# A change to a kernel

A Trainium2 kernel in raw Bass. Each change is traced through the code before it is run; then its result is given, and at the end why.

## The inputs

From the reference program:

~~~python
kernel_name = 'mk_hybrid_d1_jaxref_r8_d9f480'
~~~

The reference program's inputs, by name, type and shape:

~~~text
L0_attn_a_x: float32 [1, 2048, 128]
L0_attn_a_W_Q: float32 [128, 128]
L0_attn_a_W_K: float32 [128, 128]
L0_attn_a_W_V: float32 [128, 128]
L0_attn_a_W_O: float32 [128, 128]
L0_attn_b_w_qkv: float32 [384, 128]
L0_attn_b_w_out: float32 [128, 128]
L0_ffn_W_r: float32 [128, 128]
L0_ffn_W_k: float32 [128, 128]
L0_ffn_W_v: float32 [128, 128]
L0_ffn_mu_r: float32 [128]
L0_ffn_mu_k: float32 [128]
~~~

## The kernel

This version passes the check below. Parts that the changes do not touch are left out, as marked.

~~~python
from contextlib import ExitStack
import numpy as np
import concourse.bass as bass
# ... lines 4 to 14 stand in the diff
H = 16
HD = D // H
TILES = T // P
CH = 512
# ... lines 19 to 42 stand in the diff
            return ctx.enter_context(nc.sbuf_tensor(name, shape, dt))
# ... lines 44 to 56 stand in the diff
        w = sb("w", [P, N_W], F32)
        cs = sb("cs", [P, N_C], F32)
        cb = sb("cb", [P, N_B], BF16)
        stats = sb("stats", [P, NCH, TPC, 6], F32)
        mv = sb("mv", [P, NCH, TPC, 2], F32)
        veps = sb("veps", [P, NCH, TPC], F32)
        rstd = sb("rstd", [P, NCH, TPC], F32)
# ... lines 64 to 118 stand in the diff
        bq_psum, bk_psum, bv_psum, rot_parts_q, rot_parts_k, bv_ready, rot_ready, rot_last, feat_act, feat_ready, qft_psum, qft_ready, kv_psum, kv_ready = sems(
            "bq_psum bk_psum bv_psum rot_parts_q rot_parts_k bv_ready rot_ready rot_last feat_act feat_ready qft_psum qft_ready kv_psum kv_ready")
        n_psum, n_ready, nt_psum, nt_ready, y2_psum, y2_added = sems("n_psum n_ready nt_psum nt_ready y2_psum y2_added")
        ident = cs[:, C_ID:C_ID + P]
        block = ctx.enter_context(nc.Block())
        def kbs(c):
            return TPC * (c + 1)
# ... lines 126 to 134 left out
        def probs_slot(i):
            if i % 4 == 1:
                return x[:, :, :].rearrange("p t d -> p (t d)").rearrange("p (h q) -> p h q", h=4)
            k = (0, 0, 1, 2)[i % 4]
            return probs[:, k * 4 * CH:(k + 1) * 4 * CH].rearrange("p (h q) -> p h q", h=4)
        def at_least(eng, s, count):
            if count > 0:
                eng.wait_ge(s, count)
        def cols(n):
            return slice(CH * n, CH * (n + 1))
        def tiles(n):
            return slice(TPC * n, TPC * (n + 1))
        def ln_apply(engine, waits, l, n, dst):
            waits.wait_ge(ln_rstd[l], n + 1)
            for j in range(TPC):
                ins = engine.tensor_scalar(dst[:, P * j:P * (j + 1)], x[:, TPC * n + j, :], negmean[:, n, j:j + 1],
                                           rstd[:, n, j:j + 1], ALU.add, ALU.mult)
            ins.then_inc(xh_ready[l] if l != LN1 else ln1_ready[n], 1)
        def each(*stages):
            for stage in stages:
                for n in range(NCH):
                    stage(n)
# ... lines 157 to 163 left out
        def trail(first, second):
            for n in range(NCH + 1):
                if n < NCH:
                    first(n)
                if n:
                    second(n - 1)
        def low(n):
            return n
        def high(n):
            return 4 + n
        def key_blocks(c):
            full = [(kb, 0) for kb in range(TPC * c)]
            diagonal = [(TPC * c + j, P * j) for j in range(TPC)]
            if not full:
# ... lines 178 to 245 stand in the diff
            od = out.rearrange("(t p) d -> p t d", p=P)
            for n in range(NCH):
                sp.wait_ge(f_added, NCH + n + 1)
                sp.dma_start(od[:, tiles(n), :], x[:, tiles(n), :]).then_inc(stored, 16)
            sp.wait_ge(stored, 16 * NCH)
        @block.gpsimd
        def _(pool):
            nc.gpsimd.memset(neghalf[:], -0.5).then_inc(pool_ready, 1)
            nc.gpsimd.memset(vaug[:], 1.0).then_inc(pool_ready, 1)
# ... lines 255 to 258 left out
            def shift_of(l, n):
                rstd_of(l, n)
                pool.wait_ge(ln_rstd[l], n + 1)
                nc.gpsimd.tensor_tensor(shift_by[:, n], negmean[:, n], rstd[:, n], ALU.mult).then_inc(ln_shift[l], 1)
            def shift(f, n):
                pool.wait_ge(xt_ready[(LN2, LN4)[f]], n + 1)
                nc.gpsimd.tensor_scalar(prev_r[:, cols(n)], xt_f[:, cols(n)], omu[:, 0:1], 0.0, ALU.mult, ALU.add).then_inc(shifted, 1)
            def turned_qk(n):
# ... lines 267 to 283 stand in the diff
                turned_qk(n)
            each(lambda n: shift_of(LN4, n), lambda n: shift(1, n))
        @block.scalar
        def _(act):
            act.wait_ge(pool_ready, 1)
            nc.scalar.activation(warm[:, 0:1], neghalf[:, 0:1], ACT.Exp).then_inc(exp_done, 3)
# ... lines 290 to 315 stand in the diff
                    slot = probs_slot(i)
                    for u in range(2):
                        n = 2 * i + u
                        if u == 0:
                            act.wait_ge(pv_done, k0 + (i + 1))
                        act.wait_ge(s_done, k0 * 2 + n + 1)
                        b = 2 * score_buffer(c, n)
# ... lines 323 to 329 stand in the diff
                for j in range(TPC):
                    t = TPC * n + j
                    ins = nc.scalar.activation(xh[:, P * t:P * (t + 1)], x[:, t, :], ACT.Identity,
                                               bias=shift_by[:, n, j:j + 1], scale=rstd[:, n, j:j + 1])
                ins.then_inc(xh_ready[l], 1)
            def load_table(f):
                nc.scalar.activation(warm[:, 0:1], neghalf[:, 0:1], f)
            def relu(f, n):
                act.wait_ge(fk_psum, NCH * f + n + 1)
                nc.scalar.activation(relu_k[:, cols(n)], ps[:, high(n), :], ACT.Relu).then_inc(relu_ready, 1)
            def gate(f, n):
                act.wait_ge(fr_psum, NCH * f + n + 1)
                nc.scalar.activation(gate_r[:, cols(n)], ps[:, low(n), :], ACT.Sigmoid).then_inc(gate_ready, 1)
# ... lines 343 to 374 left out
        def _(dve):
            steps = [0]
            def then(ins):
                steps[0] += 1
                ins.then_inc(dve_step, 1)
                dve.wait_ge(dve_step, steps[0])
            def ln_stats(l, n):
# ... lines 382 to 384 left out
                for j in range(TPC):
                    dve.wait_ge(dve_step, steps[0] - TPC + 1 + j)
                    ins = nc.vector.bn_aggr(mv[:, n, j, :], stats[:, n, j, :])
                then(ins)
                nc.vector.tensor_scalar(negmean[:, n], mv[:, n, :, 0], -1.0, None, ALU.mult)
                nc.vector.tensor_scalar(veps[:, n], mv[:, n, :, 1], EPS, None, ALU.add).then_inc(ln_var[l], 1)
            def ln1_stats(n):
                dve.wait_ge(x_loaded[n], 16)
                ln_stats(LN1, n)
# ... lines 394 to 468 stand in the diff
                        continue
                    slot = probs_slot(i)[:, :, w0:w0 + P]
                    dve.wait_ge(exp_done, k0 * 2 + (3 + 2 * (i + 1)))
                    nc.vector.tensor_tensor(slot, slot, cs[:, C_TRI:C_TRI + P].unsqueeze(1).broadcast_to([P, 4, P]),
# ... lines 473 to 491 stand in the diff
            nc.vector.tensor_scalar(w_mu[:, 1], w[:, W_KK:W_KK + D], omu[:, 1:2], None, ALU.mult).then_inc(mu_ready, 1)
            normalize(NCH, 0)
            def add_y(n):
                dve.wait_ge(x_again[n], 16)
                dve.wait_ge(y_psum, n + 1)
                nc.vector.tensor_tensor(x[:, tiles(n), :], ps[:, high(n), :].rearrange("p (t d) -> p t d", t=TPC), x[:, tiles(n), :],
                                        ALU.add).then_inc(y_added, 1)
                dve.wait_ge(y_added, n + 1)
                ln_stats(LN2, n)
            def mix_r(f, n):
                dve.wait_ge(shifted, NCH * f + n + 1)
                nc.vector.scalar_tensor_tensor(mix_rt[:, cols(n)], xt_f[:, 1 + CH * n:1 + CH * (n + 1)], w[:, MU_R:MU_R + 1],
                                               prev_r[:, cols(n)], ALU.mult, ALU.add).then_inc(mixed, 1)
# ... lines 505 to 567 left out
        def _(pe):
            def turn(src, bank, done):
                for j in range(TPC):
                    ins = nc.tensor.transpose(ps[:, bank, P * j:P * (j + 1)], src[:, P * j:P * (j + 1)], ident)
                ins.then_inc(done, 1)
            def natural(bank, src, c0):
                for j in range(TPC):
                    ins = nc.tensor.matmul(ps[:, bank, P * j:P * (j + 1)], src[:, P * j:P * (j + 1)], w[:, c0:c0 + D],
                                           start=True, stop=True)
                return ins
            def turn_ln1(n):
                pe.wait_ge(ln1_ready[n], 1)
                at_least(pe, xt_ready[LN1], n)
                turn(xh_a[:, cols(n)], 0, xt_psum[LN1])
# ... lines 582 to 678 stand in the diff
            def group(c, g, nxt):
                for i in range(2, kbs(c)):
                    score(c, g, i, 0)
                    weigh(c, g, i - 2)
# ... lines 683 to 689 stand in the diff
                        score(*nxt, j, 0)
                    weigh(c, g, kbs(c) - 2 + j)
# ... lines 692 to 708 stand in the diff
            def turn_att(n):
                stage((o_norm, G * (n + 1) + 2), (exp_done, 3 + 2 * kbs_before(NCH)))
                for j in range(TPC):
                    for g in range(G):
                        a = P * (1 + G * n + g) + 32 * j
                        ins = nc.tensor.matmul(ps[32 * g:32 * (g + 1), low(n), P * j:P * (j + 1)], att[:, a:a + 32], ident,
                                               start=True, stop=True)
                ins.then_inc(att_psum, 1)
            def project(n):
                stage((att_ready, n + 1), (o_norm, G * NCH + 2) if n == NCH - 1 else (ot_ready, G * NCH + 1))
                natural(high(n), att_t[:, cols(n)], W_O).then_inc(y_psum, 1)
# ... lines 720 to 722 left out
            def mix_k_in(f, n):
                stage((xt_ready[(LN2, LN4)[f]], n + 1), ((y_added, y2_added)[f], n + 1))
                pe.wait_ge(mu_ready, 1)
                for i in range(2):
                    ins = nc.tensor.matmul(ps[:, high(n), :], w_mu[:, i], xt_f[:, CH * n + 1 - i:CH * (n + 1) + 1 - i],
                                           start=(i == 0), stop=(i == 1))
                ins.then_inc(fk_psum, 1)
            def mix_r_in(f, n):
                stage((mixed, NCH * f + n + 1), (xt_ready[(LN2, LN4)[f]], n + 1))
                ins = natural(low(n), mix_rt[:, cols(n)], W_R)
# ... lines 733 to 803 left out
            keep_clock(4, low(NCH - 1))
            in_turn(but_first(turn_ln4), lambda n: mix_k_in(1, n), lambda n: mix_rv(1, n))
# ... lines 806 to 818 stand in the diff
    ang = np.arange(T, dtype=f)[:, None] * inv[None, :]
    cos, sin = np.cos(ang), np.sin(ang)
    cos, sin = np.concatenate([cos, cos], 1), np.concatenate([-sin, sin], 1)
    for base, tab, s in ((C_CQ, cos, HD ** -0.5), (C_SQ, sin, HD ** -0.5), (C_CK, cos, 1.0), (C_SK, sin, 1.0)):
        c[:, base:base + TILES * HD] = (tab * f(s)).reshape(TILES, P, HD).transpose(1, 0, 2).reshape(P, -1)
# ... lines 824 to 855 stand in the diff
        + [np.asarray(L0_ffn_mu_r)[:, None], np.asarray(L0_ffn_mu_k)[:, None]], axis=1)
    consts, consts_b, krows, qrows = constants()
# ... lines 858 to 867 left out
~~~

## The check

Each version is built for the chip and then run in the instruction-level simulator with its race detector on. The run must end, and the outputs must be finite and agree with the reference within bounds. A version can fail by a data race, a semaphore race, a deadlock, NaN or inf, wrong values, a read of memory that it has not written, or a refusal by the build. The simulator fills memory that was never written with NaN and refuses most reads of bytes that still belong to an earlier tile.

## Change 1, to the kernel above

~~~diff
--- before.py
+++ after.py
@@ -4,11 +4,11 @@
 from concourse import mybir
 F32 = mybir.dt.float32
 BF16 = mybir.dt.bfloat16
+F32R = mybir.dt.float32r
 I32 = mybir.dt.int32
 ALU = mybir.AluOpType
 ACT = mybir.ActivationFunctionType
 AX = mybir.AxisListType
-RMAX = bass.bass_isa.ReduceOp.max
 P = 128
 T = 2048
 D = 128
@@ -19,24 +19,28 @@
 NCH = T // CH
 TPC = CH // P
 G = H // 4
+PAIRS = H // 2
 EPS = 1e-5
-PARTS = 3
-PAIR_ROWS = PARTS * PARTS * HD
-POS_ROWS = 12
-SHIFT_ROW = 96
-ROWS = SHIFT_ROW + PARTS
-CONST_ROWS = ROWS - PAIR_ROWS
-SHIFT = 32.0
+HALVES = 2
+PROD_ROWS = HALVES * HALVES * HD
+POS_ROWS = 4
+SHIFT_ROW = PROD_ROWS + POS_ROWS
+ROWS = SHIFT_ROW + HALVES
+CONST_ROWS = ROWS - PROD_ROWS
+SIDE = 64
 BOUND = 30.0
+SHIFT = -32.0
 V1 = HD + 1
 WARM_UP = 2
 W_Q, W_K, W_V, W_O, W_R, W_KK, W_VV, W_QKV, W_OUT, MU_R, MU_K = (
     0, 128, 256, 384, 512, 640, 768, 896, 1280, 1408, 1409)
 N_W = 1410
-C_ID, C_TRI, C_BLK, C_HM, C_CQ, C_SQ, C_CK, C_SK = 0, 128, 256, 384, 400, 528, 656, 784
-N_C = 912
-B_ID, B_TRI, B_HN = 0, 128, 256
-N_B = 288
+W_FIRST = W_O
+C_ID, C_SAME, C_TRI, C_BLK, C_HM, C_CQ, C_SQ, C_CK, C_SK = 0, 128, 256, 384, 512, 528, 656, 784, 912
+N_C = 1040
+C_FIRST = C_TRI
+B_ID, B_TRI = 0, 128
+N_B = 256
 def program(nc, x_in, w_in, c_in, cb_in, krow_in, qrow_in, out):
     with ExitStack() as ctx:
         def sb(name, shape, dt):
@@ -44,13 +48,9 @@
         def sem(name):
             return ctx.enter_context(nc.semaphore(name))
         ps = ctx.enter_context(nc.psum_tensor("ps", [P, 8, CH], F32))
-        kk = sb("kk", [P, H * T], BF16)
-        qq = sb("qq", [P, H * T], BF16)
         probs = sb("probs", [P, 3 * 4 * CH], F32)
         x = sb("x", [P, TILES, D], F32)
         vaug = sb("vaug", [P, TILES, H * V1], F32)
-        vgrp_area = sb("vgrp_area", [P, 2 * CH], F32)
-        vgrp = vgrp_area[:, 0:TILES * 4 * V1].rearrange("p (t v) -> p t v", t=TILES)
         ot = sb("ot", [P, CH], F32)
         o_inv = sb("o_inv", [P, 4 * TPC], F32)
         att = sb("att", [P, (1 + NCH * G) * TPC * 4 * HD], F32)
@@ -64,55 +64,61 @@
         negmean = sb("negmean", [P, NCH, TPC], F32)
         shift_by = sb("shift_by", [P, NCH, TPC], F32)
         neghalf = sb("neghalf", [P, TPC], F32)
-        norms = sb("norms", [P, 2], F32)
-        norms_all = sb("norms_all", [P, 2], F32)
+        gram = sb("gram", [P, 3, P], F32)
+        fourth = sb("fourth", [P, 1], F32)
+        largest = sb("largest", [1, 1], F32)
         flag = sb("flag", [1, 1], I32)
         warm = sb("warm", [P, 2], F32)
         negmax = sb("negmax", [P, H * TILES], F32)
-        nmp = sb("nmp", [P, 2, PARTS, P], BF16)
         omu = sb("omu", [P, 2], F32)
         rden = sb("rden", [P, TILES * H], F32)
+        parts_last = sb("parts_last", [P, 2, HALVES, CH], F32)
+        with ExitStack() as rows:
+            def row_tensor(name):
+                return rows.enter_context(nc.sbuf_tensor(name, [P, PAIRS, CH], F32R))
+            qr = [row_tensor(f"qr{n}") for n in range(NCH)]
+            kr = [row_tensor(f"kr{n}") for n in range(NCH - 1)]
+            with nc.sbuf_tensor("parts_mid", [P, 2, 2, HALVES, CH], F32) as parts_mid:
+                pass
+            kr.append(row_tensor(f"kr{NCH - 1}"))
+        parts = [probs[:, 2 * T:3 * T].rearrange("p (s i t) -> p s i t", s=2, i=HALVES), parts_mid[:, 0], parts_mid[:, 1], parts_last]
+        scr = sb("scr", [P, 16 * T], F32)
         xt_a = probs[:, 0:T]
         xh_a = probs[:, T:2 * T]
-        res = probs[:, 2 * T:3 * T].rearrange("p (b s n) -> p b s n", b=2, s=2)
-        sq = vgrp_area[:, 0:2 * CH].bitcast(BF16).rearrange("p (b s n) -> p b s n", b=2, s=2)
-        qparts, kparts = (a[:, H * CH * (NCH - 1):][:, 0:NCH * PARTS * CH].rearrange("p (n j t) -> p n j t", n=NCH, j=PARTS)
-                          for a in (qq, kk))
-        kk32 = kk[:, :].bitcast(F32)
-        qq32 = qq[:, :].bitcast(F32)
-        area = [kk32[:, T * i:T * (i + 1)] for i in range(8)] + [qq32[:, T * i:T * (i + 1)] for i in range(5)]
+        area = [scr[:, T * i:T * (i + 1)] for i in range(13)]
         (att_t, xh, prev_r, prev_k, mix_rt, mix_k, relu_k, kact, gate_r, spare, xt_b, q_tmp, qft) = area
         k_rot, k_exp, k_relu, k_feat = gate_r, spare, relu_k, kact
         q_rot, q_exp, q_relu, q_feat = prev_r, prev_k, mix_rt, mix_k
         heads_out = mix_k
         k_tmp = att_t
-        xt_f = qq32[:, 5 * T:6 * T + 1]
-        vb = qq32[:, 6 * T + 8:6 * T + 8 + TILES * (D + 1)].rearrange("p (t n) -> p t n", t=TILES)
-        kvb = qq32[:, 7 * T + CH:7 * T + CH + D + H]
-        w_mu = qq32[:, 7 * T + 2 * CH:7 * T + 2 * CH + 2 * D].rearrange("p (i n) -> p i n", i=2)
-        nmt = probs[:, 0:4 * P].rearrange("p (a b q) -> p a b q", a=2, b=2)
-        qs = nc.dram_tensor("qs", [NCH, PARTS, HD, H, CH], BF16, kind="Internal").ap()
-        ks = nc.dram_tensor("ks", [NCH, PARTS, HD, H, CH], BF16, kind="Internal").ap()
-        ms = nc.dram_tensor("ms", [2, P, PARTS, P], BF16, kind="Internal").ap()
+        xt_f = scr[:, 13 * T:14 * T + 1]
+        vb = scr[:, 14 * T + 8:14 * T + 8 + TILES * (D + 1)].rearrange("p (t n) -> p t n", t=TILES)
+        kvb = scr[:, 15 * T + CH:15 * T + CH + D + H]
+        w_mu = scr[:, 15 * T + 2 * CH:15 * T + 2 * CH + 2 * D].rearrange("p (i n) -> p i n", i=2)
+        nmt = probs[:, 0:2 * P].rearrange("p (a q) -> p a q", a=2)
+        nmp = probs[:, 2 * P:6 * P].rearrange("p (a i q) -> p a i q", a=2, i=HALVES)
+        kc = nc.dram_tensor("kc", [NCH, 2, CONST_ROWS, PAIRS, CH], F32, kind="Internal").ap()
+        qc = nc.dram_tensor("qc", [NCH, 2, CONST_ROWS, PAIRS, CH], F32, kind="Internal").ap()
+        ms = nc.dram_tensor("ms", [2, P, HALVES, P], F32, kind="Internal").ap()
         def sems(names):
             return [sem(s) for s in names.split()]
         x_loaded = [sem(f"x_loaded{n}") for n in range(NCH)]
         x_again = [sem(f"x_again{n}") for n in range(NCH)]
-        qk_loaded = [sem(f"qk_loaded{n}") for n in range(NCH)]
+        rows_loaded = [sem(f"rows_loaded{n}") for n in range(NCH)]
+        const_copied = [sem(f"const_copied{n}") for n in range(NCH)]
         const_loaded = [sem(f"const_loaded{n}") for n in range(NCH)]
-        first_loaded = sem("first_loaded")
-        w_loaded, c_loaded, cb_loaded, stored = sems("w_loaded c_loaded cb_loaded stored")
-        parts_out = [sem(f"parts_out{n}") for n in range(NCH)]
+        w_loaded, w_rest, c_loaded, c_rest, cb_loaded, stored = sems("w_loaded w_rest c_loaded c_rest cb_loaded stored")
         ln1_ready = [sem(f"ln1_ready{n}") for n in range(NCH)]
         pool_ready, dve_step = sems("pool_ready dve_step")
         ln_var, ln_rstd, ln_shift, xh_ready, xt_psum, xt_ready = (
             [sem(f"{s}{i}") for i in range(4)] for s in ("ln_var", "ln_rstd", "ln_shift", "xh_ready", "xt_psum", "xt_ready"))
-        qk_psum, v_psum, hi_ready, res_ready, mid_ready, parts_ready, v_ready = sems(
-            "qk_psum v_psum hi_ready res_ready mid_ready parts_ready v_ready")
-        norm_psum, squares, bound_ready, all_max, flag_ready, g_scores, g_max, g_turned, g_parts, g_stored, g_rows, g_step = sems(
-            "norm_psum squares bound_ready all_max flag_ready g_scores g_max g_turned g_parts g_stored g_rows g_step")
-        s_done, exp_done, mask_done, pv_done, v_staged, ot_ready, o_turned, o_recip, o_norm = sems(
-            "s_done exp_done mask_done pv_done v_staged ot_ready o_turned o_recip o_norm")
+        qk_psum, v_psum, hi_ready, parts_ready, v_ready = sems("qk_psum v_psum hi_ready parts_ready v_ready")
+        gram_psum, gram_ready, turns_psum, fourth_ready, bound_psum, flag_ready = sems(
+            "gram_psum gram_ready turns_psum fourth_ready bound_psum flag_ready")
+        g_scores, g_max, g_turned, g_parts, g_stored, g_rows, g_step = sems(
+            "g_scores g_max g_turned g_parts g_stored g_rows g_step")
+        s_done, exp_done, mask_done, pv_done, ot_ready, o_turned, o_recip, o_norm = sems(
+            "s_done exp_done mask_done pv_done ot_ready o_turned o_recip o_norm")
         att_psum, att_ready, y_psum, y_added = sems("att_psum att_ready y_psum y_added")
         mu_ready, shifted, mixed, fk_psum, fr_psum, relu_ready, gate_ready, kact_ready, fv_psum, f_added = sems(
             "mu_ready shifted mixed fk_psum fr_psum relu_ready gate_ready kact_ready fv_psum f_added")
@@ -178,68 +184,67 @@
                 return diagonal
             order = [b for pair in zip(full[:TPC - 1], diagonal) for b in pair]
             return order + diagonal[TPC - 1:] + full[TPC - 1:]
-        def first_part(c):
-            return kbs(c) // 2
-        def runs(c, part):
-            order, half = [kb for kb, _ in key_blocks(c)], first_part(c)
-            found = []
-            for kb in sorted((order[:half], order[half:])[part]):
-                if found and found[-1][1] == kb:
-                    found[-1][1] = kb + 1
-                else:
-                    found.append([kb, kb + 1])
-            return found
         def masked(c, i):
             return sum(kb >= TPC * c for kb, _ in key_blocks(c)[:i + 1])
         LN1, LN2, LN3, LN4 = range(4)
-        QK_LOADS = 16 * (PARTS + 1)
-        CONST_LOADS = 16 * 2
+        ROW_LOADS = 16 * 2 * 2 * HALVES * HALVES
+        CONST_LOADS = 16 * 2 * 2
         @block.sync
         def _(sp):
             xd = x_in.rearrange("(t p) d -> p t d", p=P)
-            for n in range(NCH):
+            def load_x(n):
                 sp.dma_start(x[:, tiles(n), :], xd[:, tiles(n), :]).then_inc(x_loaded[n], 16)
-                if n == 0:
-                    sp.dma_start(cs[:, :], c_in).then_inc(c_loaded, 16)
-                if n == 1:
-                    sp.dma_start(w[:, :], w_in).then_inc(w_loaded, 16)
+            def copy_constants(n):
+                sp.dma_start(kc[n].rearrange("s r j t -> (s r) (j t)"), krow_in[n]).then_inc(const_copied[n], 16)
+                sp.dma_start(qc[n].rearrange("s r j t -> (s r) (j t)"), qrow_in[n]).then_inc(const_copied[n], 16)
+            def constant_rows(n):
+                sp.wait_ge(const_copied[n], 32)
+                for s in range(2):
+                    a = SIDE * s + PROD_ROWS
+                    sp.dma_start(kr[n][a:a + CONST_ROWS, :, :].bitcast(F32), kc[n, s]).then_inc(const_loaded[n], 16)
+                    sp.dma_start(qr[n][a:a + CONST_ROWS, :, :].bitcast(F32), qc[n, s]).then_inc(const_loaded[n], 16)
+            def product_rows(n):
+                for m, (dst, order) in enumerate(((qr, (0, 0, 1, 1)), (kr, (0, 1, 0, 1)))):
+                    sp.wait_ge(parts_ready, 2 * n + m + 1)
+                    for r, i in enumerate(order):
+                        for s in range(2):
+                            a = SIDE * s + HD * r
+                            sp.dma_start(dst[n][a:a + HD, :, :].bitcast(F32),
+                                         parts[n][SIDE * s:SIDE * (s + 1), m, i, :]).then_inc(rows_loaded[n], 16)
+            load_x(0)
+            sp.dma_start(cs[:, 0:C_FIRST], c_in[:, 0:C_FIRST]).then_inc(c_loaded, 16)
+            sp.dma_start(w[:, 0:W_FIRST], w_in[:, 0:W_FIRST]).then_inc(w_loaded, 16)
+            load_x(1)
+            copy_constants(0)
+            load_x(2)
+            load_x(3)
+            for n in range(1, NCH):
+                copy_constants(n)
+            constant_rows(0)
+            product_rows(0)
+            sp.dma_start(cs[:, C_FIRST:N_C], c_in[:, C_FIRST:N_C]).then_inc(c_rest, 16)
+            sp.dma_start(w[:, W_FIRST:N_W], w_in[:, W_FIRST:N_W]).then_inc(w_rest, 16)
             sp.dma_start(cb[:, :], cb_in.bitcast(BF16)).then_inc(cb_loaded, 16)
-            block_cols = H * CH
-            def constant_rows(n):
-                a, b = block_cols * n, block_cols * (n + 1)
-                sp.dma_start(kk[PAIR_ROWS:ROWS, a:b], krow_in.bitcast(BF16)[:, a:b]).then_inc(const_loaded[n], 16)
-                sp.dma_start(qq[PAIR_ROWS:ROWS, a:b], qrow_in.bitcast(BF16)[:, a:b]).then_inc(const_loaded[n], 16)
-            def parts_to_dram(n):
-                sp.wait_ge(parts_ready, 2 * n + 1)
-                sp.dma_start(qs[n].rearrange("j d h t -> (d h) j t"), qparts[:, n]).then_inc(parts_out[n], 16)
-                sp.wait_ge(parts_ready, 2 * n + 2)
-                sp.dma_start(ks[n].rearrange("j d h t -> (d h) j t"), kparts[:, n]).then_inc(parts_out[n], 16)
-            def rows_from_dram(n, h0, h1, done):
-                sp.wait_ge(parts_out[n], 32)
-                a, size = block_cols * n + h0 * CH, (h1 - h0) * CH
-                q_part = qs[n, :, :, h0:h1].rearrange("j d h t -> (j d) (h t)").unsqueeze(0).broadcast_to([PARTS, PARTS * HD, size])
-                sp.dma_start(qq[0:PAIR_ROWS, a:a + size], q_part).then_inc(done, 16)
-                for i in range(PARTS):
-                    r = PARTS * HD * i
-                    k_part = ks[n, i, :, h0:h1].rearrange("d h t -> d (h t)").unsqueeze(0).broadcast_to([PARTS, HD, size])
-                    sp.dma_start(kk[r:r + PARTS * HD, a:a + size], k_part).then_inc(done, 16)
-            for n in range(NCH - 1):
+            for n in range(1, NCH - 1):
+                product_rows(n)
                 constant_rows(n)
-            parts_to_dram(0)
-            rows_from_dram(0, 0, 4, first_loaded)
-            rows_from_dram(0, 4, H, qk_loaded[0])
-            for n in range(1, NCH):
-                parts_to_dram(n)
-            for n in range(1, NCH):
-                rows_from_dram(n, 0, H, qk_loaded[n])
+            for n in range(1, NCH - 1):
+                sp.wait_ge(rows_loaded[n], ROW_LOADS)
+            product_rows(NCH - 1)
             constant_rows(NCH - 1)
             sp.wait_ge(flag_ready, 1)
             small = sp.value_load(flag[0:1, 0:1], min_val=0, max_val=1)
             with sp.If(small == 0):
+                for n in range(NCH):
+                    sp.wait_ge(const_loaded[n], CONST_LOADS)
                 sp.wait_ge(g_parts, 2)
-                sp.dma_start(ms.rearrange("a p j q -> p a (j q)"), nmp[:, :, :, :].rearrange("p a j q -> p a (j q)")).then_inc(g_stored, 16)
+                sp.dma_start(ms.rearrange("a p i q -> p a (i q)"), nmp.rearrange("p a i q -> p a (i q)")).then_inc(g_stored, 16)
                 sp.wait_ge(g_stored, 16)
-                sp.dma_start(qq[SHIFT_ROW:ROWS, :].rearrange("j (r q) -> j r q", q=P), ms.rearrange("a p j q -> j (a p) q")).then_inc(g_rows, 16)
+                for s in range(2):
+                    a = SIDE * s + SHIFT_ROW
+                    for n in range(NCH):
+                        sp.dma_start(qr[n][a:a + HALVES, :, :].bitcast(F32).rearrange("i j (b q) -> i (j b) q", q=P),
+                                     ms[s, 32 * n:32 * (n + 1)].rearrange("p i q -> i p q")).then_inc(g_rows, 16)
             sp.wait_ge(pv_done, 4 + kbs_before(NCH) - 2)
             for n in range(NCH):
                 sp.dma_start(x[:, tiles(n), :], xd[:, tiles(n), :]).then_inc(x_again[n], 16)
@@ -267,17 +272,10 @@
                 for s, (a, b) in enumerate(((q_rot, q_tmp), (k_rot, k_tmp))):
                     pool.wait_ge((rot_parts_q, rot_parts_k)[s], n + 1)
                     nc.gpsimd.tensor_tensor(a[:, cols(n)], a[:, cols(n)], b[:, cols(n)], ALU.add).then_inc(rot_ready, 1)
-            def middle_parts(n):
-                for s, pt in ((0, qparts), (1, kparts)):
-                    pool.wait_ge(res_ready, 2 * n + s + 1)
-                    nc.gpsimd.tensor_scalar(pt[:, n, 1], res[:, n % 2, s], 1.0, 0.0, ALU.mult, ALU.add).then_inc(mid_ready, 1)
             for n in range(NCH):
                 rstd_of(LN1, n)
                 if n % 2:
                     ln_apply(nc.gpsimd, pool, LN1, n, xh_a[:, cols(n)])
-            each(middle_parts)
-            pool.wait_ge(bound_ready, 1)
-            nc.gpsimd.partition_all_reduce(norms_all[:], norms[:], P, RMAX).then_inc(all_max, 1)
             each(lambda n: shift_of(LN2, n), lambda n: shift(0, n))
             each(lambda n: shift_of(LN3, n))
             for n in range(NCH - 1):
@@ -290,26 +288,24 @@
             def turned(psum, ready, n, bank, dst):
                 act.wait_ge(psum, n + 1)
                 nc.scalar.copy(dst, ps[:, bank, :]).then_inc(ready, 1)
-            def take_part(n, s):
-                at_least(act, norm_psum, n - 1)
-                pt, scale, b = ((qparts, float(HD) ** -0.5), (kparts, 1.0))[s] + (4 + 2 * s + n % 2,)
+            def take_high(n, s):
                 act.wait_ge(qk_psum, 2 * n + s + 1)
-                nc.scalar.activation(pt[:, n, 0], ps[:, b, :], ACT.Copy, scale=scale)
-                nc.scalar.activation(sq[:, n % 2, s], ps[:, b, :], ACT.Square, scale=scale).then_inc(hi_ready, 1)
+                nc.scalar.activation(parts[n][:, s, 0, :].bitcast(F32R), ps[:, 4 + 2 * s + n % 2, :], ACT.Copy,
+                                     scale=(float(HD) ** -0.5, 1.0)[s]).then_inc(hi_ready, 1)
             def take_values(n):
                 act.wait_ge(v_psum, n + 1)
                 act.wait_ge(pool_ready, 2)
                 nc.scalar.copy(vaug[:, tiles(n), 0:H * V1].rearrange("p t (h v) -> p t h v", h=H)[:, :, :, 0:HD],
-                               ps[:, n % 2, :].rearrange("p (t h v) -> p t h v", t=TPC, h=H)).then_inc(v_ready, 1)
+                               ps[:, 2 + n % 2, :].rearrange("p (t h v) -> p t h v", t=TPC, h=H)).then_inc(v_ready, 1)
             def take_xt(n):
                 turned(xt_psum[LN1], xt_ready[LN1], n, 0, xt_a[:, cols(n)])
             take_xt(0)
             for n in range(NCH):
-                take_part(n, 0)
+                take_high(n, 0)
                 if n + 1 < NCH:
                     take_xt(n + 1)
-                take_part(n, 1)
-            each(take_values)
+                take_high(n, 1)
+                take_values(n)
             def exps(c, g):
                 k0 = g * kbs(c) + kbs_before(c)
                 for i, (kb, w0) in enumerate(key_blocks(c)):
@@ -323,7 +319,7 @@
                         nc.scalar.activation(slot[:, 2 * u:2 * u + 2, w0:CH], ps[:, b:b + 2, w0:CH],
                                              ACT.Exp).then_inc(exp_done, 1)
             for c in range(NCH):
-                with act.Fori(0, G) as g:
+                for g in range(G):
                     exps(c, g)
             def ln_act(l, n):
                 act.wait_ge(ln_shift[l], n + 1)
@@ -394,75 +390,68 @@
             def ln1_apply(n):
                 if n % 2 == 0:
                     ln_apply(nc.vector, dve, LN1, n, xh_a[:, cols(n)])
-            def split(n):
-                for s, (pt, scale) in enumerate(((qparts, float(HD) ** -0.5), (kparts, 1.0))):
-                    dve.wait_ge(hi_ready, 2 * n + s + 1)
-                    if n >= 2:
-                        dve.wait_ge(parts_ready, 2 * (n - 2) + s + 1)
-                        dve.wait_ge(mid_ready, 2 * (n - 2) + s + 1)
-                    nc.vector.scalar_tensor_tensor(res[:, n % 2, s], ps[:, 4 + 2 * s + n % 2, :], scale, pt[:, n, 0],
-                                                   ALU.mult, ALU.subtract).then_inc(res_ready, 1)
-            def low_parts(n):
-                for s, pt in enumerate((qparts, kparts)):
-                    dve.wait_ge(mid_ready, 2 * n + s + 1)
-                    nc.vector.tensor_tensor(pt[:, n, 2], res[:, n % 2, s], pt[:, n, 1], ALU.subtract).then_inc(parts_ready, 1)
-            trail(ln1_stats, ln1_apply)
-            for n in range(NCH - 1):
-                split(n)
-                low_parts(n)
-            split(NCH - 1)
-            def stage_values(c, g, part):
-                for a, b in runs(c, part):
-                    ins = nc.vector.tensor_copy(vgrp[:, a:b, :], vaug[:, a:b, bass.ds(g * (4 * V1), 4 * V1)])
-                ins.then_inc(v_staged, 1)
-            dve.wait_ge(norm_psum, NCH)
-            nc.vector.tensor_reduce(norms[:, :], ps[:, 2:4, :], AX.X, ALU.max).then_inc(bound_ready, 1)
-            dve.wait_ge(all_max, 1)
-            nc.vector.tensor_scalar(flag[0:1, 0:1], norms_all[0:1, 0:1], norms_all[0:1, 1:2], BOUND ** 2,
-                                    ALU.mult, ALU.is_le).then_inc(flag_ready, 1)
-            low_parts(NCH - 1)
-            dve.wait_ge(w_loaded, 16)
-            nc.vector.tensor_scalar(omu[:, :], w[:, MU_R:MU_K + 1], -1.0, 1.0, ALU.mult, ALU.add)
+            def low_half(n, s):
+                dve.wait_ge(hi_ready, 2 * n + s + 1)
+                nc.vector.scalar_tensor_tensor(parts[n][:, s, 1, :], ps[:, 4 + 2 * s + n % 2, :], (float(HD) ** -0.5, 1.0)[s],
+                                               parts[n][:, s, 0, :], ALU.mult, ALU.subtract).then_inc(parts_ready, 1)
+            def bound(step):
+                if step == 0:
+                    dve.wait_ge(gram_psum, 1)
+                    for i in range(2):
+                        ins = nc.vector.tensor_tensor(gram[:, i, :], ps[:, 1, P * i:P * (i + 1)], cs[:, C_SAME:C_SAME + P], ALU.mult)
+                    ins.then_inc(gram_ready, 1)
+                if step == 1:
+                    dve.wait_ge(turns_psum, 1)
+                    then(nc.vector.tensor_copy(gram[:, 2, :], ps[:, 1, 0:P]))
+                    then(nc.vector.tensor_tensor(gram[:, 2, :], ps[:, 1, P:2 * P], gram[:, 2, :], ALU.mult))
+                    nc.vector.tensor_reduce(fourth[:, :], gram[:, 2, :], AX.X, ALU.add).then_inc(fourth_ready, 1)
+                if step == 2:
+                    dve.wait_ge(bound_psum, 1)
+                    then(nc.vector.tensor_reduce(largest[:, :], ps[0:1, 1, 0:P], AX.X, ALU.max))
+                    nc.vector.tensor_scalar(flag[0:1, 0:1], largest[:, :], (BOUND * float(HD) ** 0.5 / D) ** 4, None,
+                                            ALU.is_le).then_inc(flag_ready, 1)
             nc.vector.memset(ot[:], 1.0).then_inc(ot_ready, 1)
             nc.vector.memset(o_inv[:], 1.0).then_inc(o_norm, 1)
-            dve.wait_ge(ot_ready, 1)
-            dve.wait_ge(o_norm, 1)
-            dve.wait_ge(v_ready, NCH)
-            stage_values(0, 0, 0)
-            stage_values(0, 0, 1)
+            ln1_stats(0)
+            ln1_stats(1)
+            ln1_apply(0)
+            for n in range(NCH):
+                low_half(n, 0)
+                low_half(n, 1)
+                if n + 2 < NCH:
+                    ln1_stats(n + 2)
+                    ln1_apply(n + 2)
+                if n < 3:
+                    bound(n)
+            dve.wait_ge(w_rest, 16)
+            nc.vector.tensor_scalar(omu[:, :], w[:, MU_R:MU_K + 1], -1.0, 1.0, ALU.mult, ALU.add)
             dve.wait_ge(flag_ready, 1)
             small = dve.value_load(flag[0:1, 0:1], min_val=0, max_val=1)
             with dve.If(small == 0):
                 nc.vector.memset(warm[:, 1:2], 0.0).then_inc(g_max, 2)
                 for qb in range(TILES):
-                    with dve.Fori(0, H // 2) as hp:
-                        for i in range(2):
-                            dve.wait_ge(g_scores, hp * 2 + (H * qb + i + 1))
-                            row = qb // TPC * (H * TPC) + i * TPC + qb % TPC
-                            nc.vector.tensor_reduce(negmax[:, bass.ds(hp * (2 * TPC) + row, 1)],
-                                                    ps[:, 4 * i:4 * i + 4, :].rearrange("p b n -> p (b n)")[:, 0:(qb + 1) * P],
-                                                    AX.X, ALU.max, negate=True).then_inc(g_max, 1)
+                    for h in range(H):
+                        dve.wait_ge(g_scores, H * qb + h + 1)
+                        column = P * (h % 2) + 32 * (qb // TPC) + TPC * (h // 2) + qb % TPC
+                        nc.vector.tensor_reduce(negmax[:, column:column + 1],
+                                                ps[:, 4 * (h % 2):4 * (h % 2) + 4, :].rearrange("p b n -> p (b n)")[:, 0:(qb + 1) * P],
+                                                AX.X, ALU.max, negate=True).then_inc(g_max, 1)
                 for a in range(2):
                     dve.wait_ge(g_turned, a + 1)
-                    n1, n2, n3 = (nmp[:, a, j, :] for j in range(PARTS))
-                    full, rest = nmt[:, a, 0, :], nmt[:, a, 1, :]
-                    nc.vector.tensor_copy(full, ps[:, a, 0:P]).then_inc(g_step, 1)
-                    dve.wait_ge(g_step, 4 * a + 1)
-                    nc.vector.tensor_copy(n1, full).then_inc(g_step, 1)
-                    dve.wait_ge(g_step, 4 * a + 2)
-                    nc.vector.tensor_tensor(rest, full, n1, ALU.subtract).then_inc(g_step, 1)
-                    dve.wait_ge(g_step, 4 * a + 3)
-                    nc.vector.tensor_copy(n2, rest).then_inc(g_step, 1)
-                    dve.wait_ge(g_step, 4 * a + 4)
-                    nc.vector.tensor_tensor(n3, rest, n2, ALU.subtract).then_inc(g_parts, 1)
+                    nc.vector.tensor_copy(nmt[:, a, :], ps[:, a, 0:P]).then_inc(g_step, 1)
+                    dve.wait_ge(g_step, 2 * a + 1)
+                    nc.vector.tensor_copy(nmp[:, a, 0, :].bitcast(F32R), nmt[:, a, :]).then_inc(g_step, 1)
+                    dve.wait_ge(g_step, 2 * a + 2)
+                    nc.vector.tensor_tensor(nmp[:, a, 1, :], nmt[:, a, :], nmp[:, a, 0, :], ALU.subtract).then_inc(g_parts, 1)
             def normalize(c, g):
-                dve.wait_ge(o_turned, g + (G * c + 1))
+                dve.wait_ge(o_turned, G * c + g + 1)
                 sums = ps[:, 7, :].rearrange("p (a r) -> p a r", r=32)
                 nc.vector.reciprocal(o_inv[:], sums[:, :, HD]).then_inc(o_recip, 1)
-                dve.wait_ge(o_recip, g + (G * c + 1))
-                nc.vector.tensor_tensor(att[:, bass.ds(g * P + G * c * P, P)].rearrange("p (a v) -> p a v", v=HD), sums[:, :, 0:HD],
+                dve.wait_ge(o_recip, G * c + g + 1)
+                a = P * (G * c + g)
+                nc.vector.tensor_tensor(att[:, a:a + P].rearrange("p (a v) -> p a v", v=HD), sums[:, :, 0:HD],
                                         o_inv[:].unsqueeze(2).broadcast_to([P, 4 * TPC, HD]), ALU.mult).then_inc(o_norm, 1)
-            def group(c, g, nxt):
+            def group(c, g):
                 k0 = g * kbs(c) + kbs_before(c)
                 for i, (kb, w0) in enumerate(key_blocks(c)):
                     if kb < TPC * c:
@@ -473,19 +462,12 @@
                                             ALU.min).then_inc(mask_done, 1)
                     if masked(c, i) == 3:
                         normalize(c, g)
-                if nxt is not None and nxt[0] == c:
-                    dve.wait_ge(pv_done, k0 + (4 + first_part(c)))
-                    stage_values(*nxt, 0)
                 dve.wait_ge(pv_done, k0 + (4 + kbs(c)))
                 nc.vector.tensor_copy(ot[:], ps[:, 6, :]).then_inc(ot_ready, 1)
-                if nxt is not None:
-                    if nxt[0] != c:
-                        stage_values(*nxt, 0)
-                    stage_values(*nxt, 1)
+            dve.wait_ge(c_rest, 16)
             for c in range(NCH):
-                with dve.Fori(0, G - 1) as g:
-                    group(c, g, (c, g + 1))
-                group(c, G - 1, (c + 1, 0) if c + 1 < NCH else None)
+                for g in range(G):
+                    group(c, g)
             nc.vector.memset(vb[:, :, D:D + 1], 1.0)
             nc.vector.memset(xt_f[:, 0:1], 0.0)
             nc.vector.tensor_scalar(w_mu[:, 0], w[:, W_KK:W_KK + D], w[:, MU_K:MU_K + 1], None, ALU.mult)
@@ -582,97 +564,96 @@
             def query_or_key(n, s):
                 pe.wait_ge(xt_ready[LN1], n + 1)
                 if n >= 2:
-                    pe.wait_ge(res_ready, 2 * (n - 2) + s + 1)
+                    pe.wait_ge(parts_ready, 2 * (n - 2) + s + 1)
                 nc.tensor.matmul(ps[:, 4 + 2 * s + n % 2, :], w[:, (W_Q, W_K)[s]:(W_Q, W_K)[s] + D], xt_a[:, cols(n)],
                                  start=True, stop=True).then_inc(qk_psum, 1)
             def values(n):
                 at_least(pe, v_ready, n - 1)
-                natural(n % 2, xt_a[:, cols(n)], W_V).then_inc(v_psum, 1)
+                natural(2 + n % 2, xt_a[:, cols(n)], W_V).then_inc(v_psum, 1)
+            def gram_products():
+                for i, c0 in enumerate((W_Q, W_K)):
+                    ins = nc.tensor.matmul(ps[:, 1, P * i:P * (i + 1)], w[:, c0:c0 + D], w[:, c0:c0 + D], start=True, stop=True)
+                ins.then_inc(gram_psum, 1)
+            def fourth_powers():
+                pe.wait_ge(gram_ready, 1)
+                for i in range(2):
+                    ins = nc.tensor.matmul(ps[:, 1, P * i:P * (i + 1)], gram[:, i, :], gram[:, 1 - i, :], start=True, stop=True)
+                ins.then_inc(turns_psum, 1)
+            def sum_of_heads():
+                pe.wait_ge(fourth_ready, 1)
+                nc.tensor.matmul(ps[0:1, 1, 0:P], fourth[:, :], cs[:, C_SAME:C_SAME + P], start=True, stop=True).then_inc(bound_psum, 1)
             pe.wait_ge(c_loaded, 16)
             nc.tensor.transpose(ps[:, 7, 0:P], ident, ident).then_inc(pv_done, 4)
+            pe.wait_ge(w_loaded, 16)
+            gram_products()
             for _ in range(WARM_UP):
-                nc.tensor.matmul(ps[:, 7, :], ident, cs[:, 0:CH], start=True, stop=True)
-            pe.wait_ge(w_loaded, 16)
+                nc.tensor.matmul(ps[:, 7, 0:W_FIRST], ident, w[:, 0:W_FIRST], start=True, stop=True)
             def wait_rows(n):
                 pe.wait_ge(const_loaded[n], CONST_LOADS)
-                pe.wait_ge(qk_loaded[n], QK_LOADS)
-            def square_norms(n):
-                pe.wait_ge(hi_ready, 2 * n + 2)
-                for s in range(2):
-                    ins = nc.tensor.matmul(ps[32 * n:32 * (n + 1), 2 + s, :], cb[:, B_HN:B_HN + 32], sq[:, n % 2, s],
-                                           start=True, stop=True)
-                ins.then_inc(norm_psum, 1)
+                pe.wait_ge(rows_loaded[n], ROW_LOADS)
             turn_ln1(0)
             for n in range(NCH):
                 query_or_key(n, 0)
                 if n + 1 < NCH:
                     turn_ln1(n + 1)
                 query_or_key(n, 1)
-                if n == 0:
-                    pe.wait_ge(cb_loaded, 16)
-                else:
-                    square_norms(n - 1)
-            values(0)
-            values(1)
-            square_norms(NCH - 1)
-            values(2)
-            values(3)
+                values(n)
+                if n == 1:
+                    fourth_powers()
+                if n == 2:
+                    sum_of_heads()
             pe.wait_ge(flag_ready, 1)
             small = pe.value_load(flag[0:1, 0:1], min_val=0, max_val=1)
             with pe.If(small == 0):
                 pe.wait_ge(v_ready, NCH)
-                pe.wait_ge(first_loaded, QK_LOADS)
+                pe.wait_ge(parts_ready, 2 * NCH)
+                pe.wait_ge(cb_loaded, 16)
                 for n in range(NCH):
                     wait_rows(n)
                 for qb in range(TILES):
-                    with pe.Fori(0, H // 2) as hp:
-                        for i in range(2):
-                            head = hp * (2 * CH) + i * CH
-                            pe.wait_ge(g_max, hp * 2 + (H * qb + i + 1))
-                            for k0 in range(0, (qb + 1) * P, CH):
-                                k1 = min(k0 + CH, (qb + 1) * P)
-                                bank = 4 * i + k0 // CH
-                                ins = nc.tensor.matmul(ps[:, bank, 0:k1 - k0],
-                                                       qq[0:SHIFT_ROW, bass.ds(head + (H * CH * (qb // TPC) + P * (qb % TPC)), P)],
-                                                       kk[0:SHIFT_ROW, bass.ds(head + H * k0, k1 - k0)],
-                                                       start=True, stop=True)
-                            ins = nc.tensor.matmul(ps[:, bank, k1 - k0 - P:k1 - k0], cb[:, B_ID:B_ID + P], cb[:, B_TRI:B_TRI + P],
-                                                   start=False, stop=True, skip_group_check=True)
-                            ins.then_inc(g_scores, 1)
+                    for h in range(H):
+                        a, j = SIDE * (h % 2), h // 2
+                        pe.wait_ge(g_max, H * qb + h + 1)
+                        for k0 in range(0, (qb + 1) * P, CH):
+                            k1 = min(k0 + CH, (qb + 1) * P)
+                            bank = 4 * (h % 2) + k0 // CH
+                            nc.tensor.matmul(ps[:, bank, 0:k1 - k0],
+                                             qr[qb // TPC][a:a + SHIFT_ROW, j, P * (qb % TPC):P * (qb % TPC + 1)],
+                                             kr[k0 // CH][a:a + SHIFT_ROW, j, 0:k1 - k0], start=True, stop=True)
+                        nc.tensor.matmul(ps[:, bank, k1 - k0 - P:k1 - k0], cb[:, B_ID:B_ID + P], cb[:, B_TRI:B_TRI + P],
+                                         start=False, stop=True, skip_group_check=True).then_inc(g_scores, 1)
                 pe.wait_ge(g_max, H * TILES + 2)
                 for a in range(2):
                     nc.tensor.transpose(ps[:, a, 0:P], negmax[:, P * a:P * (a + 1)], ident).then_inc(g_turned, 1)
                 pe.wait_ge(g_parts, 2)
-                pe.wait_ge(g_rows, 16)
+                pe.wait_ge(g_rows, 16 * 2 * NCH)
             def score(c, g, i, u):
                 kb, w0 = key_blocks(c)[i]
                 k0 = g * kbs(c) + kbs_before(c)
                 n = 2 * i + u
                 pe.wait_ge(exp_done, k0 * 2 + (n - back(c, n) + 4))
                 for v in range(2):
-                    head = g * (4 * CH) + (2 * u + v) * CH
+                    a, j = SIDE * v, 2 * g + u
                     ins = nc.tensor.matmul(ps[:, 2 * score_buffer(c, n) + v, w0:CH],
-                                           kk[0:ROWS, bass.ds(head + (H * CH * (kb // TPC) + P * (kb % TPC)), P)],
-                                           qq[0:ROWS, bass.ds(head + (H * CH * c + w0), CH - w0)], start=True, stop=True)
+                                           kr[kb // TPC][a:a + ROWS, j, P * (kb % TPC):P * (kb % TPC + 1)],
+                                           qr[c][a:a + ROWS, j, w0:CH], start=True, stop=True)
                 ins.then_inc(s_done, 1)
             def weigh(c, g, i):
                 kb, w0 = key_blocks(c)[i]
                 k0 = g * kbs(c) + kbs_before(c)
                 if i == 0:
-                    pe.wait_ge(v_staged, g * 2 + (2 * G * c + 1))
-                    pe.wait_ge(ot_ready, g + (G * c + 1))
-                if i == first_part(c):
-                    pe.wait_ge(v_staged, g * 2 + (2 * G * c + 2))
+                    pe.wait_ge(ot_ready, G * c + g + 1)
                 pe.wait_ge(exp_done, k0 * 2 + (3 + 2 * (i + 1)))
                 if kb >= TPC * c:
-                    pe.wait_ge(mask_done, g * TPC + (TPC * G * c + masked(c, i)))
+                    pe.wait_ge(mask_done, TPC * (G * c + g) + masked(c, i))
                 for v in range(4):
-                    ins = nc.tensor.matmul(ps[32 * v:32 * v + V1, 6, w0:CH], vgrp[:, kb, V1 * v:V1 * (v + 1)], probs_slot(i)[:, v, w0:CH],
+                    h = 4 * g + v
+                    ins = nc.tensor.matmul(ps[32 * v:32 * v + V1, 6, w0:CH], vaug[:, kb, V1 * h:V1 * (h + 1)], probs_slot(i)[:, v, w0:CH],
                                            start=(i == 0), stop=(c == 0 or i == kbs(c) - 1), skip_group_check=True)
                 ins.then_inc(pv_done, 1)
             def turn_sums(c, g):
-                pe.wait_ge(ot_ready, g + (G * c + 1))
-                pe.wait_ge(o_norm, g + (G * c + 1))
+                pe.wait_ge(ot_ready, G * c + g + 1)
+                pe.wait_ge(o_norm, G * c + g + 1)
                 for j in range(TPC):
                     ins = nc.tensor.transpose(ps[:, 7, P * j:P * (j + 1)], ot[:, P * j:P * (j + 1)], ident)
                 ins.then_inc(o_turned, 1)
@@ -683,7 +664,7 @@
                     score(c, g, i, 1)
                     if i == 2:
                         turn_sums(c, g)
-                if nxt is not None and (c == 0 or nxt[0] != c):
+                if nxt is not None and nxt[0] != c:
                     wait_rows(nxt[0])
                 for j in range(2):
                     if nxt is not None:
@@ -692,17 +673,14 @@
                     if nxt is not None:
                         score(*nxt, j, 1)
             pe.wait_ge(v_ready, NCH)
-            pe.wait_ge(res_ready, 2 * NCH)
-            pe.wait_ge(bound_ready, 1)
-            pe.wait_ge(const_loaded[0], CONST_LOADS)
-            pe.wait_ge(first_loaded, QK_LOADS)
+            pe.wait_ge(parts_ready, 2 * NCH)
+            wait_rows(0)
             for i in range(2):
                 for u in range(2):
                     score(0, 0, i, u)
             for c in range(NCH):
-                with pe.Fori(0, G - 1) as g:
-                    group(c, g, (c, g + 1))
-                group(c, G - 1, (c + 1, 0) if c + 1 < NCH else None)
+                for g in range(G):
+                    group(c, g, (c, g + 1) if g + 1 < G else (c + 1, 0) if c + 1 < NCH else None)
             def stage(ready, free):
                 for s, count in (ready, free):
                     at_least(pe, s, count)
@@ -806,13 +784,14 @@
 def constants():
     f = np.float32
     def high(a):
-        return (np.ascontiguousarray(a, f).view(np.uint32) & np.uint32(0xFFFF0000)).view(f)
+        return (np.ascontiguousarray(a, f).view(np.uint32) & np.uint32(0xFFFFF000)).view(f)
     def bits(a):
         return (np.ascontiguousarray(a, f).view(np.uint32) >> np.uint32(16)).astype(np.uint16)
     c = np.zeros((P, N_C), f)
     c[:, C_ID:C_ID + P] = np.eye(P)
     k, q = np.arange(P)[:, None], np.arange(P)[None, :]
     c[:, C_TRI:C_TRI + P] = np.where(k <= q, f(3e38), f(0))
+    c[:, C_SAME:C_SAME + P] = (k // SIDE == q // SIDE) & (k % PAIRS == q % PAIRS)
     c[:, C_BLK:C_BLK + P] = k // HD == q // HD
     c[:, C_HM:C_HM + H] = k // HD == np.arange(H)[None, :]
     inv = (1.0 / f(10000.0) ** (np.arange(0, HD, 2, dtype=f) / f(HD))).astype(f)
@@ -824,32 +803,21 @@
     cb = np.zeros((P, N_B), f)
     cb[:, B_ID:B_ID + P] = np.eye(P)
     cb[:, B_TRI:B_TRI + P] = np.where(q > k, -1e30, 0.0)
-    cb[:, B_HN:B_HN + H] = k % H == np.arange(H)[None, :]
     slopes = (f(1.0) / f(256.0) ** ((np.arange(H, dtype=f) + f(1)) / f(H))).astype(f)
-    parts, rest = [], slopes
-    for _ in range(PARTS):
-        part = high(rest)
-        parts.append(part)
-        rest = rest - part
-    pos = np.arange(T)
-    hi, lo = pos // P * P, pos % P
-    krows, qrows = np.zeros((CONST_ROWS, H, T), f), np.zeros((CONST_ROWS, H, T), f)
-    for j, part in enumerate(parts):
-        r = 4 * j
-        krows[r], qrows[r] = hi[None, :], part[:, None]
-        krows[r + 1], qrows[r + 1] = part[:, None], -hi[None, :]
-        krows[r + 2], qrows[r + 2] = lo[None, :], part[:, None]
-        krows[r + 3], qrows[r + 3] = part[:, None], -lo[None, :]
-    krows[SHIFT_ROW - PAIR_ROWS:] = 1.0
-    qrows[SHIFT_ROW - PAIR_ROWS] = -SHIFT
-    krows, qrows = (r.reshape(CONST_ROWS, H, NCH, CH).transpose(0, 2, 1, 3).reshape(CONST_ROWS, H * T) for r in (krows, qrows))
-    return c, bits(cb), bits(krows), bits(qrows)
+    slope_high = high(slopes)
+    slope_low = slopes - slope_high
+    pos, one = np.arange(T, dtype=f)[None, :], np.ones((H, T), f)
+    krows = np.stack([one * pos, one * slope_high[:, None], one * pos, one * slope_low[:, None], one, one])
+    qrows = np.stack([one * slope_high[:, None], -one * pos, one * slope_low[:, None], -one * pos, one * f(SHIFT), 0 * one])
+    krows, qrows = (r.reshape(CONST_ROWS, PAIRS, 2, NCH, CH).transpose(3, 2, 0, 1, 4).reshape(NCH, 2 * CONST_ROWS, PAIRS * CH)
+                    for r in (krows, qrows))
+    return c, bits(cb), np.ascontiguousarray(krows), np.ascontiguousarray(qrows)
 def kernel(L0_attn_a_x, L0_attn_a_W_Q, L0_attn_a_W_K, L0_attn_a_W_V, L0_attn_a_W_O, L0_attn_b_w_qkv, L0_attn_b_w_out,
            L0_ffn_W_r, L0_ffn_W_k, L0_ffn_W_v, L0_ffn_mu_r, L0_ffn_mu_k):
     import concourse.bacc as bacc
     from concourse.bass_utils import run_bass_kernel_spmd
     nc = bacc.Bacc("TRN2", target_bir_lowering=False, num_devices=1)
-    w_q, w_k = (np.asarray(m).reshape(H, HD, D).transpose(1, 0, 2).reshape(D, D) for m in (L0_attn_a_W_Q, L0_attn_a_W_K))
+    w_q, w_k = (np.asarray(m).reshape(PAIRS, 2, HD, D).transpose(1, 2, 0, 3).reshape(D, D) for m in (L0_attn_a_W_Q, L0_attn_a_W_K))
     weights = np.concatenate(
         [np.asarray(m).T for m in (w_q, w_k, L0_attn_a_W_V, L0_attn_a_W_O, L0_ffn_W_r, L0_ffn_W_k,
                                    L0_ffn_W_v, L0_attn_b_w_qkv, L0_attn_b_w_out)]
~~~

### Trace

1. Inventory, in diff order.
- Constants: two fp32r halves replace three bf16 parts. `PROD_ROWS`=32, `SHIFT_ROW`=36, `ROWS`=38, `SIDE`=64; cs and cb are relaid.
- Tensors: `qr[n]`, `kr[n]`, `parts_mid`, `parts_last`, `scr`, `gram`, `fourth`, `largest` arrive; kk, qq, vgrp, norms go.
- Semaphores: `rows_loaded`, `const_copied`, `w_rest`, `c_rest`, gram ones.
- SP: constants go through DRAM, product rows go SBUF to SBUF; slow path rewritten.
- Pool: middle parts and the all-reduce go.
- ACT: `take_high`; values use banks 2 and 3; loop unrolled.
- DVE: `low_half`, `bound` and unrolled groups; staging goes.
- PE: gram products in bank 1, scores from row halves, `vaug` read directly.
- Host: row constants and the weight order.

2. Space. Bytes per partition: probs 24576, x 8192, vaug 9216, ot 2048, o_inv 64, att 17·128·4=8704, w 5640, cs 4160, cb 512. Stats through neghalf add 784, gram 1536, small ones 20, negmax 1024, omu 8, rden 1024, parts_last 8192. That is 75700. Eight row tensors of 8·512·4=16384 make 131072, and `scr` is also 131072, taken after the rows are released. The sum is 206772 against about 212992 usable; it fits with about 6 KB left.

3. Does `kr[3]` destroy `parts_mid`? Both take 16384 bytes at one address. `parts[1]` and `parts[2]` are written by ACT and DVE, and their last write carries `parts_ready`. SP waits for that in `product_rows(1)` and `(2)`, then runs `sp.wait_ge(rows_loaded[n], ROW_LOADS)` for n=1,2 before `product_rows(3)` and `constant_rows(3)`. The count is 2·4·2=16 DMAs of 16, or 256, equal to `ROW_LOADS`. The full total means all reads are over, so the overlay is ordered.

4. Row contents. A source `parts[n][64s:64s+64, m, i, :]` is [64,512] and a destination is [8,8,512]; element counts agree, partition stepping stays in dim 0, and source partition 8d+j lands at row d, pair j. The host order `transpose(1, 2, 0, 3)` puts weight row at 64s+8d+j for head 2j+s. q order (0,0,1,1) against k order (0,1,0,1) gives all four products. The bf16 kernel likewise paired a [3,24,size] source with a 72-row destination, so differing DMA shapes build. Both sides are F32, so there is no cast on an SP queue.

5. Constant rows. krows is (6,16,2048), reshaped to (6,8,2,4,512) and transposed to (4,2,6,8,512), then (4,12,4096). `kc[n]` is viewed as 12 by 4096. `const_copied` reaches 32 after both copies; four loads give 64=`CONST_LOADS`. Positions up to 2047 fit 11 mantissa bits, the bits that mask 0xFFFFF000 keeps. Products give slope·(k−q) and −32. The declaration of `krow_in` lies in omitted lines.

6. Startup order. DVE does stats 0, stats 1, apply 0; Pool applies 1. PE: query(0,0), turn 1, query(0,1), values(0). DVE: low_half(0), stats 2, apply 2, bound(0), whose `gram_psum` comes before PE's warm-up. PE n=1: turn 2 is available, values(1), then `gram_ready`. DVE n=1: low_half(1), stats 3, bound(1), waiting for `turns_psum`. PE n=2: query waits `parts_ready`≥1, turn 3 from Pool, `fourth_ready` from bound(1). DVE n=2: low_half(2), bound(2). PE n=3 needs `parts_ready`≥3 and 4. There is no cycle.

7. Banks. Query uses 4/5 and key 6/7; reuse waits for `parts_ready`, and `low_half` itself waits for ACT's `hi_ready`. Values use 2/3: n=2 needs `v_ready`≥1, n=3 needs ≥2. Bank 1 alternates between PE and DVE by `gram_psum`, `gram_ready`, `turns_psum`, `fourth_ready`, `bound_psum`; each DVE operation has one PSUM tensor input. PE waits for `flag_ready` before any score. The copy of all of `ps[:, 6, :]` reads partitions that weigh never writes; key(0) wrote the full bank first, so no NaN there.

8. Bound value. Masked Grams A and B give AB and BA; the elementwise product sums to tr((AB)²), which is at least the fourth power of the largest singular value. `(BOUND*sqrt(HD)/D)**4` matches. The `then` waits order the in-place gram[:,2] work and `largest`.

9. Early column loads. `C_SAME` is 128..256, inside the first load; DVE reaches it through `gram_psum`, behind PE's `c_loaded`. `C_TRI` is read after DVE's `c_rest`; `omu` after `w_rest`. Later PE reads of W_O follow DVE's `o_norm`/`ot_ready` counts. Does the removed `w_loaded` wait leave a hole? `w_rest` covers MU and W_KK.

10. Scores. K is 38 rows from partition 0 or 64, and the two `v` go to banks 2b and 2b+1. The Trainium skill's PSUM page says different row tiles must not access one bank at once; here the banks differ. Both operands are fp32r at widths 512 to 128. Low halves lose bits only near 2^-24 relative. `wait_rows(0)` precedes the first score, and `wait_rows(c+1)` stands before the next chunk. Whether the builder wants rounded producers for fp32r, the Trainium skill does not say.

11. Probs reuse. Slot 3 covers `parts[0]`; ACT writes it after `s_done`, behind PE's `rows_loaded[0]`. Slot 0 covers xt_a, whose readers are PE matmuls ended by `v_ready` 4 and `parts_ready` 8. Slot 1 is x, whose LN1 readers precede those counts too. xh_a likewise is consumed.

12. `vaug` read directly: ACT fills it after `pool_ready` 2, PE waits `v_ready` 4, columns 9h..9h+9 exist. Counts without staging: pv_done starts at 4, ot_ready and o_norm at 1, each rising once per group, as the waits `G * c + g + 1` expect. The memset of `ot` is ordered before its next write through PE's `ot_ready` wait.

13. `scr` over the rows: DVE's memsets of `vb` and `xt_f` follow the last group's `pv_done` wait, after every score on PE's in-order matmuls. No DMA is then writing rows, since PE waited all of `rows_loaded` and `const_loaded`.

14. Slow path. Column 128(h%2)+32(qb//4)+4(h//2)+qb%4 transposes to ms rows 32n+4j+b, matching `(j b)`. Eight DMAs give 128=`16 * 2 * NCH`. A full-array mask matmul follows a half-array one in one bank; they write in issue order, and both run only if the flag is 0.

15. Forecast: no certain fault found. The riskiest new access is the write of `kr[3]` over `parts_mid`, closed by `sp.wait_ge(rows_loaded[n], ROW_LOADS)`. Remaining doubt is fp32r legality, and the hidden input declarations.

Verdict before the run: it passes the check (chance of passing: 77 in 100).

### Result

The version passed the check. It also gave the right result on a Trainium2 chip.

## Why change 1 passed

A near version deadlocked:

~~~text
DeadlockException: Deadlock detected!
simulate(): machine quiescent with 31 timeline(s) still parked — deadlock:
  core 0 I-1396: parked on SemWait { wait: SyncWait { sync_type: semaphore, id: 165, ant_name: Some("bound_psum"), wait_mode: sem_ge_imm, wait_value: Some(1), wait_reg: None }, receive_overhead_ns: 7 }
  core 0 I-223: parked on SemWait { wait: SyncWait { sync_type: semaphore, id: 132, ant_name: Some("ln_var0"), wait_mode: sem_ge_imm, wait_value: Some(4), wait_reg: None }, receive_overhead_ns: 35 }
[cut]
~~~

From that version to this one (the hunks that bear on the fault; 2 others are left out):

~~~diff
--- before.py
+++ after.py
@@ -394,17 +395,20 @@
                 nc.vector.scalar_tensor_tensor(parts[n][:, s, 1, :], ps[:, 4 + 2 * s + n % 2, :], (float(HD) ** -0.5, 1.0)[s],
                                                parts[n][:, s, 0, :], ALU.mult, ALU.subtract).then_inc(parts_ready, 1)
-            def bound():
-                dve.wait_ge(gram_psum, 1)
-                for i in range(2):
-                    ins = nc.vector.tensor_tensor(gram[:, i, :], ps[:, 1, P * i:P * (i + 1)], cs[:, C_SAME:C_SAME + P], ALU.mult)
-                ins.then_inc(gram_ready, 1)
-                dve.wait_ge(turns_psum, 1)
-                then(nc.vector.tensor_copy(gram[:, 2, :], ps[:, 1, 0:P]))
-                then(nc.vector.tensor_tensor(gram[:, 2, :], ps[:, 1, P:2 * P], gram[:, 2, :], ALU.mult))
-                nc.vector.tensor_reduce(fourth[:, :], gram[:, 2, :], AX.X, ALU.add).then_inc(fourth_ready, 1)
-                dve.wait_ge(bound_psum, 1)
-                then(nc.vector.tensor_reduce(largest[:, :], ps[0:1, 1, 0:P], AX.X, ALU.max))
-                nc.vector.tensor_scalar(flag[0:1, 0:1], largest[:, :], (BOUND * float(HD) ** 0.5 / D) ** 4, None,
-                                        ALU.is_le).then_inc(flag_ready, 1)
+            def bound(step):
+                if step == 0:
+                    dve.wait_ge(gram_psum, 1)
+                    for i in range(2):
+                        ins = nc.vector.tensor_tensor(gram[:, i, :], ps[:, 1, P * i:P * (i + 1)], cs[:, C_SAME:C_SAME + P], ALU.mult)
+                    ins.then_inc(gram_ready, 1)
+                if step == 1:
+                    dve.wait_ge(turns_psum, 1)
+                    then(nc.vector.tensor_copy(gram[:, 2, :], ps[:, 1, 0:P]))
+                    then(nc.vector.tensor_tensor(gram[:, 2, :], ps[:, 1, P:2 * P], gram[:, 2, :], ALU.mult))
+                    nc.vector.tensor_reduce(fourth[:, :], gram[:, 2, :], AX.X, ALU.add).then_inc(fourth_ready, 1)
+                if step == 2:
+                    dve.wait_ge(bound_psum, 1)
+                    then(nc.vector.tensor_reduce(largest[:, :], ps[0:1, 1, 0:P], AX.X, ALU.max))
+                    nc.vector.tensor_scalar(flag[0:1, 0:1], largest[:, :], (BOUND * float(HD) ** 0.5 / D) ** 4, None,
+                                            ALU.is_le).then_inc(flag_ready, 1)
             nc.vector.memset(ot[:], 1.0).then_inc(ot_ready, 1)
             nc.vector.memset(o_inv[:], 1.0).then_inc(o_norm, 1)
@@ -418,6 +422,6 @@
                     ln1_stats(n + 2)
                     ln1_apply(n + 2)
-                if n == 0:
-                    bound()
+                if n < 3:
+                    bound(n)
             dve.wait_ge(w_rest, 16)
             nc.vector.tensor_scalar(omu[:, :], w[:, MU_R:MU_K + 1], -1.0, 1.0, ALU.mult, ALU.add)
~~~

The easiest place to break is the startup ring between DVE and PE. PE issues `sum_of_heads()` at n=2, after `turn_ln1(3)`. That turn waits on `ln1_ready[3]`, which Pool raises only once `ln1_stats(3)` has brought `ln_var[0]` to 4.

In the near version DVE ran the whole `bound()` at n=0, when only stats 0, 1 and 2 had been issued. It then stood at `dve.wait_ge(bound_psum, 1)`, so `ln1_stats(3)` in trip n=1 was never reached, and neither was PE's `sum_of_heads()`. The message names both ends: a wait for `bound_psum` 1 (likely DVE) and one for `ln_var0` 4 (likely Pool's `rstd_of`, whose body is left out). The PE link comes from the code; the printed part of the message does not show it.

Here `if n < 3:` with `bound(n)` matches PE's order. Step 0 needs only the Gram products issued before the loop. Step 1 needs `fourth_powers()`, behind `turn_ln1(2)`, whose apply ran in DVE's trip 0. Step 2 comes after `ln1_stats(3)` in trip 1, so turn 3 can finish. The rule is from the code: an in-order engine must issue, before a wait, everything the awaited signal needs.

The trace in hindsight. The forecast was right. Step 6 decided it: it walks DVE and PE trip by trip and puts stats 3 before bound(1) and turn 3 before bound(2), the order the near version lacked. It does not say how narrow that order is, and step 15 names the `kr[3]` overlay as riskiest instead. The recounts hold: 206772 bytes, 16 DMAs making 256, and 8 slow-path DMAs making 128. The result settles, for this kernel's way of filling the rows only, the fp32r doubt of step 10, and it settles the hidden declarations of step 5. Step 14's slow path is not shown to have run. Step 10's precision figure was an estimate.

To carry over. When a chain of handshakes between two in-order engines is inserted into a pipelined loop, list what the partner issues before each answering signal, and check that this engine has already issued all that those earlier instructions need, here the statistics of the last chunk.
